# A change to a kernel

A Trainium2 kernel in Tile for eight cores. Each change is traced through the code before it is run; then its result is given, and at the end why.

## The inputs

From the reference program:

~~~python
kernel_name = 'mk_macaron_d1_jaxref_r8_27e66d'
~~~

The reference program's inputs, by name, type and shape, before any split over the cores:

~~~text
L0_attn_x: bfloat16 [8, 256, 256]
L0_attn_w_q: bfloat16 [256, 256]
L0_attn_w_k: bfloat16 [256, 256]
L0_attn_w_v: bfloat16 [256, 256]
L0_attn_w_o: bfloat16 [256, 256]
L0_attn_gate: bfloat16 [1]
L0_attn_memories: bfloat16 [4, 256, 256]
L0_attn_memory_norms: bfloat16 [4, 256]
L0_ffn_w_gate: bfloat16 [256, 64]
L0_ffn_w_shared_up: bfloat16 [256, 128]
L0_ffn_w_shared_down: bfloat16 [64, 256]
L0_ffn_w_up: bfloat16 [64, 256, 64]
L0_ffn_w_down: bfloat16 [64, 32, 256]
~~~

## The kernel

This version passes the check below. Parts that the changes do not touch are left out, as marked.

~~~python
import concourse.tile as tile
from concourse import bass, mybir
from contextlib import ExitStack
BF = mybir.dt.bfloat16
F32 = mybir.dt.float32
ACT = mybir.ActivationFunctionType
OP = mybir.AluOpType
AX = mybir.AxisListType
GROUPS = [list(range(8))]
def input_shard_spec():
    return {"L0_attn_x": (("core_a", "core_b", "hbm"), None, None)}
class K:
    def __init__(self, tc, ins, outs):
        self.turn = 0
        self.tc, self.nc, self.outs = tc, tc.nc, outs
        self.ins = {k: v[tuple(slice(None) for _ in v.shape)] for k, v in ins.items()}
    def ps(self, shape, dtype=F32, name="ps", b=None):
        if b is None:
            k, self.turn = self.turn, (self.turn + 1) % 8
        else:
            k = (self.base + b) % 8
        return self.psum.tile(shape, dtype, name=name, tag=f"b{k}")
    def mm(self, out, lhsT, rhs, start, stop=True):
        return self.nc.tensor.matmul(out, lhsT, rhs, start=start, stop=stop, skip_group_check=True)
    def loads(self):
        nc, ins = self.nc, self.ins
        W = self.wp
        self.x0 = W.tile([128, 2, 256], BF, name="x0")
        nc.sync.dma_start(out=self.x0[:], in_=ins["L0_attn_x"].flatten_outer_dims().rearrange("(t p) c -> p t c", p=128))
        self.wg = W.tile([128, 2, 64], BF, name="wg")
# ... lines 31 to 33 left out
        for q in range(8):
            if q % 2 == 0:
                t2 = W.tile([128, 8, 4, 64], BF, name=f"wu{q}")
                for a in range(2):
                    nc.sync.dma_start(out=t2[64 * a:64 * a + 64].rearrange("p e j h -> p e (j h)"), in_=up[a, :, 4 * q:4 * q + 8, :])
            self.wut.append(t2[:, 4 * (q % 2):4 * (q % 2) + 4])
            self.wu.append(W.tile([128, 4, 2, 4, 32], BF, name=f"wr{q}"))
        self.wsu = W.tile([128, 4, 128], BF, name="wsu")
        for a in range(2):
            nc.sync.dma_start(out=self.wsu[64 * a:64 * a + 64], in_=ins["L0_ffn_w_shared_up"].rearrange("(p j) e -> p j e", j=4))
        self.wsd = W.tile([128, 256], BF, name="wsd")
        nc.vector.memset(self.wsd[64:128, :], 0.0)
        nc.sync.dma_start(out=self.wsd[0:64, :], in_=ins["L0_ffn_w_shared_down"])
        down = ins["L0_ffn_w_down"].rearrange("(a q e) h c -> a (e h) q c", a=2, e=4)
        for q in range(2):
            t = W.tile([128, 2, 4, 256], BF, name=f"wd{q}")
            for a in range(2):
                nc.sync.dma_start(out=t[:, a], in_=down[a, :, 4 * q:4 * q + 4, :])
            self.wd.append(t)
        self.wn = {n: W.tile([128, 2, 256], BF, name="n" + n) for n in ("w_q", "w_k", "w_v", "w_o")}
        for n in ("w_q", "w_k", "w_v"):
            self.load_weight(n)
        self.gate = W.tile([128, 1], BF, name="gate")
        nc.sync.dma_start(out=self.gate[:], in_=ins["L0_attn_gate"].unsqueeze(0).to_broadcast([128, 1]))
        self.nrm = W.tile([4, 256], BF, name="nrm")
        nc.sync.dma_start(out=self.nrm[:], in_=ins["L0_attn_memory_norms"])
        self.mem = W.tile([128, 4, 2, 256], BF, name="mem")
    def load_weight(self, n):
        self.nc.sync.dma_start(out=self.wn[n][:], in_=self.ins["L0_attn_" + n].rearrange("(t p) c -> p t c", p=128))
    def load_attention(self):
        self.load_weight("w_o")
        self.nc.sync.dma_start(out=self.mem[:], in_=self.ins["L0_attn_memories"].rearrange("m (t p) e -> p m t e", p=128))
    def relay(self, q):
        eng = self.nc.gpsimd if q in (1, 3, 5, 6, 7) else self.nc.vector
        for v in range(2):
            eng.tensor_copy(out=self.wu[q][:, :, v], in_=self.wut[q][:, :, :, 32 * v:32 * v + 32].rearrange("p e j h -> p j e h"))
    def consts(self):
        nc, C = self.nc, self.cp
        g = nc.gpsimd
        U32 = mybir.dt.uint32
        self.junk = C.tile([128, 512], BF, name="junk")
        nc.vector.memset(self.junk[:].bitcast(U32), 0x3C003C00)
        self.pid = nc.vector.partition_id()
        self.eps = C.tile([128, 1], F32, name="eps")
        nc.vector.memset(self.eps[:], 1e-5)
        self.eps4 = C.tile([128, 1], F32, name="eps4")
        nc.vector.memset(self.eps4[:], 4e-5)
        self.neg1 = C.tile([128, 1], F32, name="neg1")
        nc.vector.memset(self.neg1[:], -1.0)
        one = C.tile([128, 128], F32, name="one")
        g.memset(one[:], 1.0)
        self.ones32 = one
        self.mean32 = C.tile([128, 128], F32, name="mean32")
        nc.vector.memset(self.mean32[:], 1.0 / 256)
        self.id32 = C.tile([128, 128], F32, name="id32")
        g.affine_select(out=self.id32[:], in_=one[:], pattern=[[-1, 128]], compare_op=OP.is_equal, fill=0.0, base=0, channel_multiplier=1)
        tri = C.tile([8, 8], BF, name="tri")
        g.affine_select(out=tri[:], in_=one[0:8, 0:8], pattern=[[1, 8]], compare_op=OP.is_gt, fill=0.0, base=0, channel_multiplier=-1)
        self.id = C.tile([128, 128], BF, name="idb")
        g.tensor_copy(out=self.id[:], in_=self.id32[:])
        self.id2 = C.tile([128, 128], BF, name="id2")
        nc.vector.tensor_scalar_mul(out=self.id2[:], in0=self.id32[:], scalar1=2.0)
        self.um = C.tile([128, 257], BF, name="um")
        g.memset(self.um[:, 128:257], 1.0)
        g.affine_select(out=self.um[:, 0:128], in_=one[:], pattern=[[1, 128]], compare_op=OP.is_gt, fill=0.0, base=0, channel_multiplier=-1)
        self.onesb = self.um[:, 256:257]
        self.tri = tri
        self.wm = C.tile([32, 2, 256], BF, name="wm")
        self.negb = C.tile([128, 128], BF, name="negb")
        nc.vector.memset(self.negb[:], -1.0)
        self.hs = C.tile([128, 256], BF, name="hs")
        nc.vector.memset(self.hs[64:128, :], 0.0)
    def consts2(self):
        nc, C = self.nc, self.cp
# ... lines 108 to 110 left out
        NEG = -1.0e9
        zero = C.tile([128, 128], BF, name="zero")
        g.memset(zero[:], 0.0)
        self.mqk = C.tile([128, 128], BF, name="mqk")
        self.mkq = C.tile([128, 128], BF, name="mkq")
        g.affine_select(out=self.mqk[:], in_=zero[:], pattern=[[-1, 128]], compare_op=OP.is_ge, fill=NEG, base=0, channel_multiplier=1)
        g.affine_select(out=self.mkq[:], in_=zero[:], pattern=[[1, 128]], compare_op=OP.is_ge, fill=NEG, base=0, channel_multiplier=-1)
        self.aug = C.tile([128, 1], F32, name="aug")
        a4 = C.tile([128, 4], F32, name="a4")
        g.affine_select(out=a4[:], in_=one[:, 0:4], pattern=[[-32, 4]], compare_op=OP.is_equal, fill=0.0, base=-16, channel_multiplier=1)
        self.a4 = a4
        self.wqp = C.tile([128, 2, 16, 32], BF, name="wqp")
        g.memset(self.wqp[:].bitcast(U32), 0)
        self.wkp = C.tile([128, 2, 16, 32], BF, name="wkp")
        g.memset(self.wkp[:].bitcast(U32), 0)
        self.negm = [C.tile([128, n, 4, 32], BF, name=f"negm{k}") for k, n in enumerate((4, 2, 2))]
        for t in self.negm:
            g.memset(t[:].bitcast(U32), 0)
        self.vaug = C.tile([128, 2, 16, 17], BF, name="vaug")
        g.memset(self.vaug[:, :, :, 16], 1.0)
    def bank(self, dtype=F32, name="b", b=None):
        return self.ps([128, 512 if dtype == F32 else 1024], dtype, name=name, b=b)[:]
    def warm(self, n):
        p = self.bank(name="wu")
        for k in range(n):
            self.mm(p, self.junk[:, 0:128], self.junk[:], start=(k == 0))
    def attn_weights(self, names, b=None):
        nc, C = self.nc, self.cp
        ps = {}
        for n in names:
            src = self.wn[n]
            q = self.bank(BF, name="wT", b=b)
            p = q[:, 0:512].rearrange("p (j c) -> p j c", j=2)
            for j in range(2):
                for t in range(2):
                    blk = src[:, t, j::2] if n != "w_o" else src[:, t, j * 128:(j + 1) * 128]
                    nc.tensor.transpose(p[:, j, t * 128:(t + 1) * 128], blk, self.id[:])
            if n == "w_v":
                self.nT = C.tile([128, 2, 4], BF, name="nT")
                self.nT32 = C.tile([128, 2, 4], F32, name="nT32")
                for t in range(2):
                    nc.tensor.transpose(q[:, 512 + 4 * t:516 + 4 * t], self.nrm[:, t * 128:(t + 1) * 128], self.id[0:4, 0:4])
                norms = q[:, 512:520].rearrange("p (t m) -> p t m", t=2)
            ps[n] = p
        def evacuate():
            for n, p in ps.items():
                if n == "w_q":
                    self.wqT = C.tile([128, 2, 256], BF, name="wqT")
                    nc.scalar.activation(out=self.wqp[:, :, :, 0:16], in_=p.rearrange("p j (h d) -> p j h d", d=16), func=ACT.Copy, scale=0.25)
                    nc.scalar.copy(out=self.wqT[:], in_=p)
                elif n == "w_k":
                    nc.scalar.copy(out=self.wkp[:, :, :, 0:16], in_=p.rearrange("p j (h d) -> p j h d", d=16))
                elif n == "w_v":
                    self.wvT = C.tile([128, 2, 256], BF, name="wvT")
                    nc.scalar.copy(out=self.wvT[:], in_=p)
                    nc.scalar.copy(out=self.nT[:], in_=norms)
                    nc.scalar.activation(out=self.nT32[:], in_=norms, func=ACT.Copy, scale=1.0 / 256)
                else:
                    self.woT = C.tile([128, 2, 256], BF, name="woT")
                    nc.scalar.copy(out=self.woT[:], in_=p)
        return evacuate
    def gates(self):
        nc, C = self.nc, self.cp
        self.g = C.tile([128, 2], F32, name="g")
        nc.scalar.activation(out=self.g[:, 0:1], in_=self.gate[:], func=ACT.Exp, scale=-1.0)
        nc.scalar.activation(out=self.g[:, 1:2], in_=self.gate[:], func=ACT.Exp, scale=1.0)
    def finish_gates(self):
        nc = self.nc
        nc.vector.tensor_reduce(out=self.aug[:], in_=self.a4[:], axis=AX.X, op=OP.add)
        nc.vector.tensor_scalar_add(out=self.g[:], in0=self.g[:], scalar1=1.0)
        nc.vector.reciprocal(out=self.g[:], in_=self.g[:])
    def stats(self, x, t):
        nc, S = self.nc, self.sp
        if t == 0:
            self.st = S.tile([128, 2, 6], F32, name="st")
            self.mv = S.tile([128, 2, 2], F32, name="mv")
            self.rs = S.tile([128, 2], F32, name="rs")
        nc.vector.bn_stats(out=self.st[:, t, :], in_=x)
        nc.vector.bn_aggr(out=self.mv[:, t, :], in_=self.st[:, t, :])
    def rstd(self, t, eps=None):
        nc = self.nc
        nc.scalar.activation(out=self.rs[:, t:t + 1], in_=self.mv[:, t, 1:2], func=ACT.Ln, bias=(eps or self.eps)[:])
        nc.scalar.activation(out=self.rs[:, t:t + 1], in_=self.rs[:, t:t + 1], func=ACT.Exp, scale=-0.5)
    def xhat(self, out, x, mv, rs, t):
        self.nc.vector.tensor_scalar(out=out, in0=x, scalar1=mv[:, t, 0:1], scalar2=rs[:, t:t + 1], op0=OP.subtract, op1=OP.mult)
    def raw_transpose(self, x, first):
        nc, S = self.nc, self.sp
        if first:
# ... lines 199 to 202 left out
            xr = S.tile([128, 2, 256], BF, name="xr")
            nc.scalar.copy(out=xr[:], in_=p[:, 0:512].rearrange("p (j c) -> p j c", j=2))
            return xr
        xr = S.tile([128, 2, 256], F32, name="xr32")
        ps = [self.bank(name="xr") for t in range(2)]
# ... lines 208 to 213 left out
    def norm_ffn(self, x):
        nc, S = self.nc, self.sp
        xnb = S.tile([128, 2, 256], BF, name="xnb")
        xT = S.tile([128, 4, 256], BF, name="xT")
        pb = [self.bank(BF, name="xTp") for t in range(2)]
        for t in range(2):
            self.xhat(xnb[:, t], x[t], self.mv, self.rs, t)
            for j in range(4):
                for a in range(2):
                    nc.tensor.transpose(pb[t][64 * a:64 * a + 64, 128 * j:128 * j + 128], xnb[:, t, j::4], self.id[:])
        for t in range(2):
            nc.scalar.copy(out=xT[:, :, t * 128:(t + 1) * 128], in_=pb[t][:, 0:512].rearrange("p (j c) -> p j c", j=4))
        self.nrs = S.tile([128, 2], F32, name="nrs")
        nc.gpsimd.tensor_scalar_mul(out=self.nrs[:], in0=self.rs[:], scalar1=-1.0)
        return xT
    def norm_attn(self, acc, x1):
        nc, S = self.nc, self.sp
        xn = [S.tile([128, 256], BF, name=f"xna{t}") for t in range(2)]
        xT = [S.tile([128, 2, 128], BF, name=f"xTa{t}") for t in range(2)]
        def hat(t):
            self.xhat(xn[t][:], acc[t], self.mv, self.rs, t)
        def half(t):
            nc.vector.tensor_scalar_mul(out=x1[:, t, :], in0=acc[t], scalar1=0.5)
        def transpose(t):
            p = self.bank(BF, name="xTp", b=7)
            for j in range(2):
                nc.tensor.transpose(p[:, 128 * j:128 * j + 128], xn[t][:, j::2], self.id[:])
            nc.scalar.copy(out=xT[t][:], in_=p[:, 0:256].rearrange("p (j c) -> p j c", j=2))
        return hat, half, transpose, xT
    def logits(self, xr, first, between=None):
        nc, S = self.nc, self.sp
        b = self.bank(name="gate")
        lg = b[:, 0:128].rearrange("p (t e) -> p t e", t=2)
        if first:
            self.ncs = self.cp.tile([128, 64], F32, name="ncs")
            for j in range(2):
                self.mm(b[:, 128:192], self.negb[:], self.wg[:, j, :], start=(j == 0))
        for t in range(2):
            for j in range(2):
                self.mm(lg[:, t, :], xr[:, j, t * 128:(t + 1) * 128] if first else xr[t][:, j, :], (self.wg if first else self.wg32)[:, j, :], start=(not first and t == 0 and j == 0))
        xT = between() if between else None
        if first:
            self.relay(0)
            self.relay(1)
            nc.vector.tensor_copy(out=self.ncs[:], in_=b[:, 128:192])
        z = S.tile([128, 2, 64], F32, name="z")
        for t in range(2):
            nc.vector.scalar_tensor_tensor(out=z[:, t, :], in0=self.ncs[:], scalar=self.mv[:, t, 0:1], in1=lg[:, t, :], op0=OP.mult, op1=OP.add)
        return (xT, z) if between else z
    def open_counts(self, li):
        allc = self.sp.tile([8, 64], BF, name=f"allc{li}")
        stack = ExitStack()
        cc = stack.enter_context(self.tc.collective(replica_groups=GROUPS, shared_outs=[allc[:]], sems=1))
        self.counts = (allc, stack, cc)
    def ffn(self, x, z, xT, li, out_dt, tail):
        nc, S = self.nc, self.sp
# ... lines 270 to 273 left out
        nrs = self.nrs
        banks = {}
        h = [S.tile([128, 2, 256], BF, name=f"h{kk}") for kk in range(8)]
        def up(kk):
            ps = [self.bank(name=f"up{a}") for a in range(2)]
            wu = self.wu[kk]
            for gv in range(2):
                for j in range(4):
                    for a in range(2):
                        r = slice(64 * a, 64 * a + 64)
                        self.mm(ps[a][:, 256 * gv:256 * gv + 256], wu[r, j, gv].rearrange("p e h -> p (e h)"), xT[r, j, :], start=(gv == 0 and j == 0), stop=(j == 3))
            banks[kk] = ps
        def silu(kk, direct=False):
            sg = S.tile([128, 2, 256], BF, name="sg", bufs=3)
            for a in range(2):
                nc.scalar.activation(out=sg[:, a], in_=banks[kk][a][:, 0:256], func=ACT.Silu)
                if direct:
                    nc.vector.tensor_mul(out=h[kk][:, a], in0=sg[:, a], in1=banks[kk][a][:, 256:512])
            if direct:
                return
            vb = S.tile([128, 2, 256], BF, name="vb", bufs=3)
            for a in range(2):
                nc.scalar.copy(out=vb[:, a], in_=banks[kk][a][:, 256:512])
            nc.vector.tensor_mul(out=h[kk][:], in0=sg[:], in1=vb[:])
        s = S.tile([128, 2, 64], F32, name="s")
        top = S.tile([128, 2, 8], F32, name="top")
        mask = S.tile([128, 2, 64], BF, name="mask")
        ws = S.tile([128, 2, 64], F32, name="ws")
        den = S.tile([128, 2], F32, name="den")
        w = S.tile([128, 2, 64], BF, name="w")
# ... lines 304 to 316 left out
        cnt = S.tile([1, 64], BF, name=f"cnt{li}")
# ... lines 318 to 341 left out
        wbs = S.tile([128, 8, 2, 256], BF, name="wbs")
# ... lines 343 to 357 left out
        pws = S.tile([32, 512], F32, name="pws")
        nc.scalar.copy(out=pws[:], in_=pw[0:32, :])
# ... lines 360 to 362 left out
        if first:
            self.relay(7)
            self.wg32 = self.cp.tile([128, 2, 64], F32, name="wg32")
            nc.gpsimd.tensor_copy(out=self.wg32[:], in_=self.wg[:])
            self.ind = self.cp.tile([8, 1], BF, name="ind")
# ... lines 368 to 372 left out
        def weigh(kk):
            nc.vector.tensor_mul(out=h[kk][:], in0=h[kk][:], in1=wbs[:, kk])
# ... lines 375 to 384 left out
        self.base = self.turn
# ... lines 386 to 395 left out
        sgs = S.tile([64, 256], BF, name="sgs")
        nc.scalar.activation(out=sgs[:], in_=sh[1][0:64, 0:256], func=ACT.Silu)
        nc.scalar.preload_act_table_set("natural_log_exp_and_others")
        if first:
# ... lines 400 to 402 left out
        if first:
            for t in range(2):
                self.mm(acc[t], self.id2[:], x[:, t, :], start=True, stop=False)
        def down(kk, t):
            for m in range(2):
                self.mm(acc[t], h[kk][:, m, t * 128:(t + 1) * 128], self.wd[kk // 4][:, m, kk % 4, :], start=(not first and kk == 0 and m == 0), stop=(kk == 7 and m == 1))
        for kk in range(4, 8):
            weigh(kk)
        y = S.tile([128, 2, 256], out_dt, name=f"y{li}")
        for t in range(2):
            for kk in range(8):
                down(kk, t)
                if kk == 2:
                    self.mm(acc[t], self.hs[:, t * 128:(t + 1) * 128], self.wsd[:], start=False, stop=False)
                if t == 1 and kk == 6 and first:
                    norm[2](0)
            if first:
                if t == 1:
                    self.attn_weights(["w_o"], 5)()
                self.stats(acc[t], t)
                self.rstd(t, self.eps4)
                if t == 0:
                    self.finish_gates()
                    norm = self.norm_attn(acc, y)
                    norm[0](0)
                    norm[1](0)
            else:
                nc.vector.scalar_tensor_tensor(out=y[:, t, :], in0=acc[t], scalar=0.5, in1=x[:, t, :], op0=OP.mult, op1=OP.add)
                tail(y, t)
        if first:
            return self.attention(norm, y)
        return acc, y
    def attention(self, norm, x1):
        nc, S = self.nc, self.sp
        hat, half, transpose, xT = norm
        ROWS = [slice(32 * j, 32 * j + 32) for j in range(4)]
        B2, B3, B4, B5, B6, B0, B1, B7 = range(8)
        q = [S.tile([128, 4, 128], BF, name=f"q{t}") for t in range(2)]
        k = [S.tile([128, 4, 128], BF, name=f"k{t}") for t in range(2)]
        qa = [S.tile([128, n, 128], BF, name=f"qa{c}") for c, n in enumerate((4, 2, 2))]
        pr = [[S.tile([128, 4, 128], BF, name=f"pr{c}{j}") for j in range(4)] for c in range(3)]
        loc = [S.tile([128, 16, 16], BF, name=f"loc{t}") for t in range(2)]
        sb, eb = {}, {}
        def project(w, t, b):
            p = self.ps([128, 4, 128], name="pj", b=b)
            for i in range(4):
                for j in range(2):
                    self.mm(p[:, i, :], w[:, j, 4 * i:4 * i + 4, :].rearrange("p a b -> p (a b)"), xT[t][:, j, :], start=(i == 0 and j == 0))
            return p
        def take(o, p, vector=False):
            if vector:
                nc.vector.tensor_scalar_add(out=o[:], in0=p[:], scalar1=self.aug[:])
            else:
                nc.scalar.activation(out=o[:], in_=p[:], func=ACT.Identity, bias=self.aug[:])
        def mask(into, c, j, b, m):
            p = self.ps([128, 4, 128], name="sc", b=b)
            into[c, j] = p
            o = p[:] if c == 0 else p[:, 1::2, :]
            n = 4 if c == 0 else 2
            self.mm(o, self.id[:], m[:].unsqueeze(1).to_broadcast([128, n, 128]), start=True, stop=False)
        def s_score(c, js):
            if c == 0:
                for i in range(4):
                    for j in js:
                        r = ROWS[j]
                        self.mm(sb[c, j][:, i, :], q[0][r, i, :], k[0][r, i, :], start=False)
                return
            for i in range(2):
                for kt in range(2):
                    for j in js:
                        r, e = ROWS[j], 2 * (c - 1) + i
                        self.mm(sb[c, j][:, 2 * i + kt, :], q[1][r, e, :], k[kt][r, e, :], start=False)
        def rowmax(c, js):
            for j in js:
                p = sb[c, j][:] if c == 0 else sb[c, j][:].rearrange("p (i a) b -> p i (a b)", i=2)
                nc.vector.tensor_reduce(out=self.negm[c][:, :, j, 16], in_=p, axis=AX.X, op=OP.max, negate=True)
        def fold(c, b):
            n = 4 if c == 0 else 2
            p = self.ps([128, n, 128], name="qa", b=b)
            self.mm(p[:], self.id[:], q[0][:] if c == 0 else q[1][:, 2 * c - 2:2 * c, :], start=True, stop=False)
            for i in range(n):
                self.mm(p[:, i, :], self.negm[c][:, i].rearrange("p a b -> p (a b)"), self.id[:], start=False)
            return lambda: nc.scalar.copy(out=qa[c][:], in_=p[:])
        def e_score(c):
            if c == 0:
                for i in range(4):
                    for j, r in enumerate(ROWS):
                        self.mm(eb[c, j][:, i, :], k[0][r, i, :], qa[0][r, i, :], start=False)
                return
            for i in range(2):
                for kt in range(2):
                    for j, r in enumerate(ROWS):
                        self.mm(eb[c, j][:, 2 * i + kt, :], k[kt][r, 2 * (c - 1) + i, :], qa[c][r, i, :], start=False)
        def exps(c, js):
            for j in js:
                nc.scalar.activation(out=pr[c][j][:], in_=eb[c, j][:], func=ACT.Exp)
        def values(c, av, start):
            n = 4 if c == 0 else 2
            for j in range(4):
                for i in range(n):
                    h = 4 * (i if c == 0 else 2 * (c - 1) + i) + j
                    for kt in range(1 if c == 0 else 2):
                        self.mm(av[:, h, :], pr[c][j][:, i if c == 0 else 2 * i + kt, :], self.vaug[:, kt, h, :], start=(start and j == 0 and i == 0 and kt == 0))
        def divide(t, av, hs):
            rs = S.tile([128, 16], F32, name=f"rsum{t}")
            n = hs.stop - hs.start
            nc.vector.reciprocal(out=rs[:, hs], in_=av[:, hs, 16])
            nc.vector.tensor_mul(out=loc[t][:, hs, :], in0=av[:, hs, 0:16], in1=rs[:, hs].unsqueeze(2).to_broadcast([128, n, 16]))
        mask(sb, 0, 0, B2, self.mqk)
        pk = project(self.wkp, 0, B5)
        take(k[0], pk)
        pq = project(self.wqp, 0, B4)
        hat(1)
        take(q[0], pq, True)
        half(1)
        mask(sb, 0, 1, B3, self.mqk)
        transpose(1)
        mask(sb, 0, 2, B6, self.mqk)
        mask(sb, 0, 3, B0, self.mqk)
        s_score(0, range(4))
        pk = project(self.wkp, 1, B7)
        take(k[1], pk)
        pq = project(self.wqp, 1, B5)
        take(q[1], pq)
        rowmax(0, range(4))
        qf = self.ps([128, 2, 256], name="qf", b=B1)
        for t in range(2):
            for m in range(2):
                for j in range(2):
                    self.mm(qf[:, m, t * 128:(t + 1) * 128], self.wqT[:, j, m * 128:(m + 1) * 128], xT[t][:, j, :], start=(t == 0 and m == 0 and j == 0))
        self.mm(qf[:], self.um[:, 129:257], self.junk[:], start=False)
        sig = S.tile([128, 2, 256], BF, name="sig")
        sums = S.tile([128, 2], F32, name="sums")
        em = S.tile([128, 2, 256], F32, name="em")
        nc.scalar.activation(out=em[:], in_=qf[:], func=ACT.Exp, bias=self.neg1[:])
        for d in range(2):
            nc.vector.scalar_tensor_tensor(out=sig[:, d, :], in0=em[:, d, :], scalar=1.0, in1=qf[:, d, :], op0=OP.min, op1=OP.max, accum_out=sums[:, d:d + 1])
        vp = self.ps([128, 2, 256], name="vpp", b=B4)
        for t in range(2):
            for j in range(2):
                self.mm(vp[:, t, :], xT[t][:, j, :], self.wvT[:, j, :], start=(t == 0 and j == 0))
        nc.scalar.activation(out=self.vaug[:, :, :, 0:16], in_=vp[:].rearrange("p t (h d) -> p t h d", d=16), func=ACT.Copy, scale=self.g[:, 1:2])
        SB = [B7, B2, B3, B5]
        for j in range(4):
            mask(sb, 1, j, SB[j], self.mqk)
        s_score(1, range(4))
        take_qa = fold(0, B6)
        take_qa()
        EB = [B0, B1, B6, B4]
        rp = self.bank(name="rp", b=B4)
        rl = rp[:, 64:68]
        for t in range(2):
            for d in range(2):
                self.mm(rp[:, 4 * t:4 * t + 4], sig[:, d, t * 128:(t + 1) * 128], self.nT[:, d, :], start=(t == 0 and d == 0))
        for d in range(2):
            self.mm(rl, sums[:, d:d + 1].to_broadcast([128, 128]), self.nT32[:, d, :], start=False)
        rowmax(1, [0])
        rec = S.tile([128, 8], F32, name="rec")
        mx = S.tile([128, 1], F32, name="mx")
        we = S.tile([128, 4], F32, name="we")
        wsum = S.tile([128, 1], F32, name="wsum")
        nc.vector.tensor_reduce(out=mx[:], in_=rl, axis=AX.X, op=OP.max, negate=True)
        nc.vector.tensor_scalar_max(out=rec[:], in0=rp[:, 0:8], scalar1=1e-6)
        nc.scalar.activation(out=we[:], in_=rl, func=ACT.Exp, bias=mx[:], accum_out=wsum[:])
        for j in range(4):
            mask(eb, 0, j, EB[j], self.mkq)
        e_score(0)
        exps(0, range(4))
        rowmax(1, [1])
        nc.vector.reciprocal(out=rec[:], in_=rec[:])
        nc.vector.reciprocal(out=wsum[:], in_=wsum[:])
        rowmax(1, [2])
        nc.vector.tensor_scalar(out=we[:], in0=we[:], scalar1=wsum[:], scalar2=self.g[:, 0:1], op0=OP.mult, op1=OP.mult)
        rowmax(1, [3])
        coef = S.tile([128, 2, 4], BF, name="coef")
        nc.vector.tensor_mul(out=coef[:], in0=rec[:].rearrange("p (t m) -> p t m", t=2), in1=we[:].unsqueeze(1).to_broadcast([128, 2, 4]))
        for js in ((0, 1), (2, 3)):
            for j in js:
                mask(sb, 2, j, SB[j], self.mqk)
            s_score(2, js)
            if js[0] == 0:
                take_qa = fold(1, B1)
                take_qa()
        EB = [B6, B4, B0, B1]
        for j in range(4):
            mask(eb, 1, j, EB[j], self.mkq)
        e_score(1)
        rowmax(2, range(4))
        exps(1, range(4))
        av0 = self.ps([128, 16, 17], name="av0", b=B7)
        values(0, av0, True)
        cpn = []
        for t in range(2):
            p = self.ps([128, 4, 128], name="cpn", b=(B2, B3)[t])
            for m in range(4):
                self.mm(p[:, m, :], coef[:, t, m:m + 1].to_broadcast([128, 128]), self.id[:], start=(m == 0))
            cpn.append(p)
        take_qa = fold(2, B5)
        take_qa()
        EB = [B6, B4, B0, B1]
        for j in range(4):
            mask(eb, 2, j, EB[j], self.mkq)
        e_score(2)
        exps(2, range(4))
        divide(0, av0, slice(0, 16))
        cb = [S.tile([128, 4, 128], BF, name=f"cb{t}") for t in range(2)]
        sgc = [S.tile([128, 2, 4, 128], BF, name=f"sgc{t}") for t in range(2)]
        av1 = self.ps([128, 16, 17], name="av1", b=B5)
        values(1, av1, True)
        for t in range(2):
            nc.vector.tensor_copy(out=cb[t][:], in_=cpn[t][:])
            for d in range(2):
                nc.vector.tensor_mul(out=sgc[t][:, d], in0=cb[t][:], in1=sig[:, d:d + 1, t * 128:(t + 1) * 128].to_broadcast([128, 4, 128]))
            if t == 0:
                divide(1, av1, slice(0, 8))
        ops = [self.bank(name="op", b=(B2, B3)[t]) for t in range(2)]
        comb = self.ps([128, 2, 2, 128], name="comb", b=B7)
        cT = [S.tile([128, 2, 128], BF, name=f"cT{t}") for t in range(2)]
        def residual(t):
            self.mm(ops[t][:, 0:256], self.id32[:], x1[:, t, :], start=True, stop=False)
            for j in range(2):
                self.mm(ops[t][:, 256 + 128 * j:384 + 128 * j], x1[:, t, j::2], self.id32[:], start=False, stop=False)
        def memory(t):
            for dt in range(2):
                for m in range(4):
                    for d in range(2):
                        self.mm(comb[:, t, dt, :], self.mem[:, m, d, dt * 128:(dt + 1) * 128], sgc[t][:, d, m, :], start=(t == 0 and dt == 0 and m == 0 and d == 0), stop=False)
        def locT(t, dt):
            self.mm(comb[:, t, dt, :], loc[t][:, 8 * dt:8 * dt + 8, :].rearrange("p a b -> p (a b)"), self.id[:], start=False)
        def output(t):
            nc.scalar.copy(out=cT[t][:], in_=comb[:, t])
            for dt in range(2):
                self.mm(ops[t][:, 0:256], cT[t][:, dt, :], self.woT[:, dt, :], start=False, stop=(dt == 1))
            for j in range(2):
                for dt in range(2):
                    self.mm(ops[t][:, 256 + 128 * j:384 + 128 * j], self.woT[:, dt, j::2], cT[t][:, dt, :], start=False, stop=(dt == 1))
        memory(0)
        residual(0)
        locT(0, 0)
        locT(0, 1)
        memory(1)
        locT(1, 0)
        output(0)
        residual(1)
        values(2, av1, False)
        divide(1, av1, slice(8, 16))
        locT(1, 1)
        self.stats(ops[0][:, 0:256], 0)
        self.rstd(0)
        output(1)
        self.stats(ops[1][:, 0:256], 1)
        xr = [S.tile([128, 2, 128], F32, name=f"xr32{t}") for t in range(2)]
        self.rstd(1)
        self.turn = (self.base + B4) % 8
        xT = self.norm_ffn([o[:, 0:256] for o in ops])
        for t in range(2):
            nc.scalar.copy(out=xr[t][:], in_=ops[t][:, 256:512].rearrange("p (j c) -> p j c", j=2))
        z = self.logits(xr, False)
        x2 = S.tile([128, 2, 256], F32, name="x2")
        for t in range(2):
            nc.scalar.copy(out=x2[:, t, :], in_=ops[t][:, 0:256])
        return x2, xT, z
    def tail(self, y, t):
        nc = self.nc
        if y is None:
            self.every = [self.sp.tile([128, 8, 256], BF, name=f"every{k}") for k in range(2)]
            self.tail_stack = ExitStack()
            self.cc = self.tail_stack.enter_context(self.tc.collective(replica_groups=GROUPS, shared_outs=[e[:] for e in self.every], sems=2))
            return
        every = self.every[t]
        inc = self.cc.remote_dma_broadcast_einops(every[:], y[:, t, :], remote_sem=self.cc.sems[t], repeat="R p f -> S p R f")
        self.incs = getattr(self, "incs", []) + [inc]
        if t == 0:
            return
        out = self.outs[0][:, :, :].rearrange("r (t p) c -> p r t c", p=128)
        for k in range(2):
            self.cc.wait_inc(self.cc.sems[k], self.incs[k], acquire=[self.every[k][:]])
        self.tail_stack.close()
        for k in range(2):
            for q in range(2):
                eng = nc.sync if q == 0 else nc.scalar
                eng.dma_start(out=out[:, 4 * q:4 * q + 4, k, :], in_=self.every[k][:, 4 * q:4 * q + 4, :])
    def body(self):
# ... lines 686 to 701 left out
    def run(self):
        tc, nc = self.tc, self.nc
        with tc.sbuf_pool(name="w", bufs=1) as self.wp, tc.sbuf_pool(name="c", bufs=1) as self.cp, \
                tc.sbuf_pool(name="s", bufs=1) as self.sp:
            with tc.manual_schedule():
                self.body()
def kernel(tc, ins, outs):
    K(tc, ins, outs).run()
~~~

## The check

Each version is built for the chip and then run in the instruction-level simulator with its race detector on. The run must end, and the outputs must be finite and agree with the reference within bounds. A version can fail by a data race, a semaphore race, a deadlock, NaN or inf, wrong values, a read of memory that it has not written, or a refusal by the build. The simulator fills memory that was never written with NaN and refuses most reads of bytes that still belong to an earlier tile. Tile gives a tile its slot at its first write; tiles of one tag take their slots in the order in which the code first writes them, while other ready work may be reordered; a deadlock over slots is found when the kernel is built. The race detector takes semaphore waits and drains, with what follows from them, as order. Queue order serves between TensorE's matmuls and transposes, except in the row-tile case below; on another engine it does not order a compute instruction's write after an earlier compute instruction's read, whatever the distance. It also counts as data races, when nothing orders them, two engines on one PSUM bank and 32-partition quadrant, reads included; two matmuls from different row tiles of one tiling mode into one bank and quadrant; and two Pool instructions in which different Q7 cores both read or both write the same 16 partitions, the cores being counted from each operand's start partition. A wait on an engine's compute instruction covers its earlier compute instructions. Most reads of SBUF or PSUM bytes last written under another tensor's name are refused, padding included.

## Change 1, to the kernel above

~~~diff
--- before.py
+++ after.py
@@ -59,7 +59,8 @@
         nc.sync.dma_start(out=self.nrm[:], in_=ins["L0_attn_memory_norms"])
         self.mem = W.tile([128, 4, 2, 256], BF, name="mem")
     def load_weight(self, n):
-        self.nc.sync.dma_start(out=self.wn[n][:], in_=self.ins["L0_attn_" + n].rearrange("(t p) c -> p t c", p=128))
+        pat = "(p t) c -> p t c" if n == "w_o" else "(t p) c -> p t c"
+        self.nc.sync.dma_start(out=self.wn[n][:], in_=self.ins["L0_attn_" + n].rearrange(pat, p=128))
     def load_attention(self):
         self.load_weight("w_o")
         self.nc.sync.dma_start(out=self.mem[:], in_=self.ins["L0_attn_memories"].rearrange("m (t p) e -> p m t e", p=128))
@@ -167,7 +168,7 @@
                     nc.scalar.activation(out=self.nT32[:], in_=norms, func=ACT.Copy, scale=1.0 / 256)
                 else:
                     self.woT = C.tile([128, 2, 256], BF, name="woT")
-                    nc.scalar.copy(out=self.woT[:], in_=p)
+                    nc.scalar.copy(out=self.woT[:].rearrange("p j (c t) -> p j t c", t=2), in_=p.rearrange("p j (t c) -> p j t c", t=2))
         return evacuate
     def gates(self):
         nc, C = self.nc, self.cp
@@ -417,6 +418,10 @@
                 if t == 1 and kk == 6 and first:
                     norm[2](0)
             if first:
+                if t == 0:
+                    pre = [self.ps([128, 4, 128], name="sc", b=k) for k in (0, 1, 4)]
+                    blocks = self.mqk[:].unsqueeze(1).to_broadcast([128, 4, 128])
+                    nc.vector.tensor_copy(out=pre[0][:], in_=blocks)
                 if t == 1:
                     self.attn_weights(["w_o"], 5)()
                 self.stats(acc[t], t)
@@ -426,18 +431,20 @@
                     norm = self.norm_attn(acc, y)
                     norm[0](0)
                     norm[1](0)
+                    for p in pre[1:]:
+                        nc.scalar.copy(out=p[:], in_=blocks)
             else:
                 nc.vector.scalar_tensor_tensor(out=y[:, t, :], in0=acc[t], scalar=0.5, in1=x[:, t, :], op0=OP.mult, op1=OP.add)
                 tail(y, t)
         if first:
-            return self.attention(norm, y)
+            return self.attention(norm, y, pre)
         return acc, y
-    def attention(self, norm, x1):
+    def attention(self, norm, x1, pre):
         nc, S = self.nc, self.sp
         hat, half, transpose, xT = norm
         ROWS = [slice(32 * j, 32 * j + 32) for j in range(4)]
         B2, B3, B4, B5, B6, B0, B1, B7 = range(8)
-        q = [S.tile([128, 4, 128], BF, name=f"q{t}") for t in range(2)]
+        q = [[S.tile([128, 2, 128], BF, name=f"q{t}{c}") for c in range(2)] for t in range(2)]
         k = [S.tile([128, 4, 128], BF, name=f"k{t}") for t in range(2)]
         qa = [S.tile([128, n, 128], BF, name=f"qa{c}") for c, n in enumerate((4, 2, 2))]
         pr = [[S.tile([128, 4, 128], BF, name=f"pr{c}{j}") for j in range(4)] for c in range(3)]
@@ -451,9 +458,9 @@
             return p
         def take(o, p, vector=False):
             if vector:
-                nc.vector.tensor_scalar_add(out=o[:], in0=p[:], scalar1=self.aug[:])
+                nc.vector.tensor_scalar_add(out=o, in0=p, scalar1=self.aug[:])
             else:
-                nc.scalar.activation(out=o[:], in_=p[:], func=ACT.Identity, bias=self.aug[:])
+                nc.scalar.activation(out=o, in_=p, func=ACT.Identity, bias=self.aug[:])
         def mask(into, c, j, b, m):
             p = self.ps([128, 4, 128], name="sc", b=b)
             into[c, j] = p
@@ -465,37 +472,42 @@
                 for i in range(4):
                     for j in js:
                         r = ROWS[j]
-                        self.mm(sb[c, j][:, i, :], q[0][r, i, :], k[0][r, i, :], start=False)
+                        self.mm(sb[c, j][:, i, :], q[0][i // 2][r, i % 2, :], k[0][r, i, :], start=False)
                 return
             for i in range(2):
                 for kt in range(2):
                     for j in js:
                         r, e = ROWS[j], 2 * (c - 1) + i
-                        self.mm(sb[c, j][:, 2 * i + kt, :], q[1][r, e, :], k[kt][r, e, :], start=False)
+                        self.mm(sb[c, j][:, 2 * i + kt, :], q[1][e // 2][r, e % 2, :], k[kt][r, e, :], start=False)
         def rowmax(c, js):
             for j in js:
                 p = sb[c, j][:] if c == 0 else sb[c, j][:].rearrange("p (i a) b -> p i (a b)", i=2)
                 nc.vector.tensor_reduce(out=self.negm[c][:, :, j, 16], in_=p, axis=AX.X, op=OP.max, negate=True)
         def fold(c, b):
             n = 4 if c == 0 else 2
-            p = self.ps([128, n, 128], name="qa", b=b)
-            self.mm(p[:], self.id[:], q[0][:] if c == 0 else q[1][:, 2 * c - 2:2 * c, :], start=True, stop=False)
+            shared = not isinstance(b, int)
+            p = b if shared else self.ps([128, n, 128], name="qa", b=b)
+            for i in range(0, n, 2):
+                self.mm(p[:, i:i + 2, :], self.id[:], q[0][i // 2][:] if c == 0 else q[1][c - 1][:], start=(i == 0 and not shared), stop=False)
             for i in range(n):
                 self.mm(p[:, i, :], self.negm[c][:, i].rearrange("p a b -> p (a b)"), self.id[:], start=False)
-            return lambda: nc.scalar.copy(out=qa[c][:], in_=p[:])
-        def e_score(c):
-            if c == 0:
-                for i in range(4):
-                    for j, r in enumerate(ROWS):
-                        self.mm(eb[c, j][:, i, :], k[0][r, i, :], qa[0][r, i, :], start=False)
-                return
-            for i in range(2):
-                for kt in range(2):
-                    for j, r in enumerate(ROWS):
-                        self.mm(eb[c, j][:, 2 * i + kt, :], k[kt][r, 2 * (c - 1) + i, :], qa[c][r, i, :], start=False)
+            return lambda: nc.scalar.copy(out=qa[c][:], in_=p[:, 0:n, :])
+        def e_score(c, js, banks=None):
+            if banks:
+                for j, b in zip(js, banks):
+                    eb[c, j] = self.ps([128, 4, 128], name="sc", b=b)
+            for i in range(4 if c == 0 else 2):
+                for kt in range(1 if c == 0 else 2):
+                    for j in js:
+                        r = ROWS[j]
+                        self.mm(eb[c, j][:, i if c == 0 else 2 * i + kt, :], k[kt][r, i if c == 0 else 2 * (c - 1) + i, :], qa[c][r, i, :], start=(banks is not None and i == 0 and kt == 0))
         def exps(c, js):
             for j in js:
                 nc.scalar.activation(out=pr[c][j][:], in_=eb[c, j][:], func=ACT.Exp)
+        def affine(c):
+            for j in range(4):
+                blk = pr[c][j][:] if c == 0 else pr[c][j][:, 1::2, :]
+                nc.gpsimd.affine_select(out=blk, in_=blk, pattern=[[0, 4 if c == 0 else 2], [1, 128]], compare_op=OP.is_ge, fill=0.0, base=0, channel_multiplier=-1)
         def values(c, av, start):
             n = 4 if c == 0 else 2
             for j in range(4):
@@ -508,22 +520,27 @@
             n = hs.stop - hs.start
             nc.vector.reciprocal(out=rs[:, hs], in_=av[:, hs, 16])
             nc.vector.tensor_mul(out=loc[t][:, hs, :], in0=av[:, hs, 0:16], in1=rs[:, hs].unsqueeze(2).to_broadcast([128, n, 16]))
-        mask(sb, 0, 0, B2, self.mqk)
+        for j in range(3):
+            sb[0, j] = pre[j]
         pk = project(self.wkp, 0, B5)
-        take(k[0], pk)
+        take(k[0][:], pk[:])
         pq = project(self.wqp, 0, B4)
         hat(1)
-        take(q[0], pq, True)
+        take(q[0][0][:], pq[:, 0:2, :], True)
+        take(q[0][1][:], pq[:, 2:4, :])
         half(1)
-        mask(sb, 0, 1, B3, self.mqk)
+        mask(sb, 0, 3, B0, self.mqk)
         transpose(1)
-        mask(sb, 0, 2, B6, self.mqk)
-        mask(sb, 0, 3, B0, self.mqk)
         s_score(0, range(4))
         pk = project(self.wkp, 1, B7)
-        take(k[1], pk)
+        take(k[1][:], pk[:])
         pq = project(self.wqp, 1, B5)
-        take(q[1], pq)
+        for c in range(2):
+            take(q[1][c][:], pq[:, 2 * c:2 * c + 2, :])
+        xhl = [[S.tile([128, 256], BF, name=f"xhl{t}{k}") for k in range(2)] for t in range(2)]
+        for t in range(2):
+            nc.gpsimd.tensor_copy(out=xhl[t][0][:], in_=x1[:, t, :])
+            nc.gpsimd.tensor_sub(out=xhl[t][1][:], in0=x1[:, t, :], in1=xhl[t][0][:])
         rowmax(0, range(4))
         qf = self.ps([128, 2, 256], name="qf", b=B1)
         for t in range(2):
@@ -537,19 +554,17 @@
         nc.scalar.activation(out=em[:], in_=qf[:], func=ACT.Exp, bias=self.neg1[:])
         for d in range(2):
             nc.vector.scalar_tensor_tensor(out=sig[:, d, :], in0=em[:, d, :], scalar=1.0, in1=qf[:, d, :], op0=OP.min, op1=OP.max, accum_out=sums[:, d:d + 1])
-        vp = self.ps([128, 2, 256], name="vpp", b=B4)
-        for t in range(2):
-            for j in range(2):
-                self.mm(vp[:, t, :], xT[t][:, j, :], self.wvT[:, j, :], start=(t == 0 and j == 0))
-        nc.scalar.activation(out=self.vaug[:, :, :, 0:16], in_=vp[:].rearrange("p t (h d) -> p t h d", d=16), func=ACT.Copy, scale=self.g[:, 1:2])
         SB = [B7, B2, B3, B5]
         for j in range(4):
             mask(sb, 1, j, SB[j], self.mqk)
         s_score(1, range(4))
-        take_qa = fold(0, B6)
-        take_qa()
-        EB = [B0, B1, B6, B4]
-        rp = self.bank(name="rp", b=B4)
+        fold(0, B6)()
+        vp = self.ps([128, 2, 256], name="vpp", b=B4)
+        for t in range(2):
+            for j in range(2):
+                self.mm(vp[:, t, :], xT[t][:, j, :], self.wvT[:, j, :], start=(t == 0 and j == 0))
+        nc.scalar.activation(out=self.vaug[:, :, :, 0:16], in_=vp[:].rearrange("p t (h d) -> p t h d", d=16), func=ACT.Copy, scale=self.g[:, 1:2])
+        rp = self.bank(name="rp", b=B1)
         rl = rp[:, 64:68]
         for t in range(2):
             for d in range(2):
@@ -564,10 +579,9 @@
         nc.vector.tensor_reduce(out=mx[:], in_=rl, axis=AX.X, op=OP.max, negate=True)
         nc.vector.tensor_scalar_max(out=rec[:], in0=rp[:, 0:8], scalar1=1e-6)
         nc.scalar.activation(out=we[:], in_=rl, func=ACT.Exp, bias=mx[:], accum_out=wsum[:])
-        for j in range(4):
-            mask(eb, 0, j, EB[j], self.mkq)
-        e_score(0)
-        exps(0, range(4))
+        e_score(0, (0, 1, 2), (B0, B6, B4))
+        e_score(0, (3,), (B1,))
+        exps(0, range(3))
         rowmax(1, [1])
         nc.vector.reciprocal(out=rec[:], in_=rec[:])
         nc.vector.reciprocal(out=wsum[:], in_=wsum[:])
@@ -576,19 +590,19 @@
         rowmax(1, [3])
         coef = S.tile([128, 2, 4], BF, name="coef")
         nc.vector.tensor_mul(out=coef[:], in0=rec[:].rearrange("p (t m) -> p t m", t=2), in1=we[:].unsqueeze(1).to_broadcast([128, 2, 4]))
-        for js in ((0, 1), (2, 3)):
-            for j in js:
-                mask(sb, 2, j, SB[j], self.mqk)
-            s_score(2, js)
-            if js[0] == 0:
-                take_qa = fold(1, B1)
-                take_qa()
-        EB = [B6, B4, B0, B1]
-        for j in range(4):
-            mask(eb, 1, j, EB[j], self.mkq)
-        e_score(1)
+        for j in (0, 1):
+            mask(sb, 2, j, SB[j], self.mqk)
+        s_score(2, (0, 1))
+        fold(1, B0)()
+        exps(0, [3])
+        affine(0)
+        for j in (2, 3):
+            mask(sb, 2, j, SB[j], self.mqk)
+        s_score(2, (2, 3))
+        e_score(1, (0, 1, 2), (B6, B4, B0))
+        e_score(1, (3,), (B1,))
         rowmax(2, range(4))
-        exps(1, range(4))
+        exps(1, range(3))
         av0 = self.ps([128, 16, 17], name="av0", b=B7)
         values(0, av0, True)
         cpn = []
@@ -597,31 +611,43 @@
             for m in range(4):
                 self.mm(p[:, m, :], coef[:, t, m:m + 1].to_broadcast([128, 128]), self.id[:], start=(m == 0))
             cpn.append(p)
-        take_qa = fold(2, B5)
-        take_qa()
+        p = self.ps([128, 4, 128], name="qa", b=B5)
+        wog = p[:, 2, :].rearrange("p (d e) -> p d e", d=2)
+        for d in range(2):
+            for t in range(2):
+                self.mm(wog[:, d, :], self.wn["w_o"][:, t, d * 128:(d + 1) * 128], self.wg[:, t, :], start=(d == 0 and t == 0))
+        fold(2, p)()
+        wogs = [S.tile([128, 2, 64], BF, name=f"wog{m}") for m in range(2)]
+        nc.vector.tensor_copy(out=wogs[0][:], in_=wog)
+        nc.vector.tensor_sub(out=wogs[1][:], in0=wog, in1=wogs[0][:])
+        exps(1, [3])
+        affine(1)
         EB = [B6, B4, B0, B1]
         for j in range(4):
             mask(eb, 2, j, EB[j], self.mkq)
-        e_score(2)
+        e_score(2, (0, 1))
+        e_score(2, (2, 3))
         exps(2, range(4))
-        divide(0, av0, slice(0, 16))
         cb = [S.tile([128, 4, 128], BF, name=f"cb{t}") for t in range(2)]
         sgc = [S.tile([128, 2, 4, 128], BF, name=f"sgc{t}") for t in range(2)]
-        av1 = self.ps([128, 16, 17], name="av1", b=B5)
-        values(1, av1, True)
-        for t in range(2):
+        av1 = self.bank(name="av1", b=B5)
+        lg = av1[:, 272:400].rearrange("p (t e) -> p t e", t=2)
+        av1 = av1[:, 0:272].rearrange("p (h d) -> p h d", d=17)
+        ops = [self.bank(name="op", b=(B2, B3)[t]) for t in range(2)]
+        comb = self.ps([128, 2, 2, 128], name="comb", b=B7)
+        cT = [S.tile([128, 2, 128], BF, name=f"cT{t}") for t in range(2)]
+        xr = [S.tile([128, 2, 128], F32, name=f"xr32{t}") for t in range(2)]
+        def spread(t):
             nc.vector.tensor_copy(out=cb[t][:], in_=cpn[t][:])
             for d in range(2):
                 nc.vector.tensor_mul(out=sgc[t][:, d], in0=cb[t][:], in1=sig[:, d:d + 1, t * 128:(t + 1) * 128].to_broadcast([128, 4, 128]))
-            if t == 0:
-                divide(1, av1, slice(0, 8))
-        ops = [self.bank(name="op", b=(B2, B3)[t]) for t in range(2)]
-        comb = self.ps([128, 2, 2, 128], name="comb", b=B7)
-        cT = [S.tile([128, 2, 128], BF, name=f"cT{t}") for t in range(2)]
         def residual(t):
-            self.mm(ops[t][:, 0:256], self.id32[:], x1[:, t, :], start=True, stop=False)
+            for m in range(2):
+                self.mm(ops[t][:, 0:256], self.id[:], xhl[t][m][:], start=(m == 0), stop=False)
             for j in range(2):
-                self.mm(ops[t][:, 256 + 128 * j:384 + 128 * j], x1[:, t, j::2], self.id32[:], start=False, stop=False)
+                for m in range(2):
+                    self.mm(ops[t][:, 256 + 128 * j:384 + 128 * j], xhl[t][m][:, j::2], self.id[:], start=False)
+            nc.scalar.copy(out=xr[t][:], in_=ops[t][:, 256:512].rearrange("p (j c) -> p j c", j=2))
         def memory(t):
             for dt in range(2):
                 for m in range(4):
@@ -629,36 +655,62 @@
                         self.mm(comb[:, t, dt, :], self.mem[:, m, d, dt * 128:(dt + 1) * 128], sgc[t][:, d, m, :], start=(t == 0 and dt == 0 and m == 0 and d == 0), stop=False)
         def locT(t, dt):
             self.mm(comb[:, t, dt, :], loc[t][:, 8 * dt:8 * dt + 8, :].rearrange("p a b -> p (a b)"), self.id[:], start=False)
+        def plain_logits(t):
+            for j in range(2):
+                self.mm(lg[:, t, :], xr[t][:, j, :], self.wg32[:, j, :], start=False, stop=False)
         def output(t):
             nc.scalar.copy(out=cT[t][:], in_=comb[:, t])
             for dt in range(2):
                 self.mm(ops[t][:, 0:256], cT[t][:, dt, :], self.woT[:, dt, :], start=False, stop=(dt == 1))
-            for j in range(2):
+        def output_logits(t):
+            for m in range(2):
                 for dt in range(2):
-                    self.mm(ops[t][:, 256 + 128 * j:384 + 128 * j], self.woT[:, dt, j::2], cT[t][:, dt, :], start=False, stop=(dt == 1))
+                    self.mm(lg[:, t, :], cT[t][:, dt, :], wogs[m][:, dt, :], start=False)
+        divide(0, av0, slice(0, 16))
+        spread(0)
+        residual(0)
         memory(0)
-        residual(0)
+        values(1, av1, True)
+        divide(1, av1, slice(0, 8))
+        spread(1)
+        residual(1)
         locT(0, 0)
         locT(0, 1)
+        plain_logits(0)
+        plain_logits(1)
         memory(1)
         locT(1, 0)
         output(0)
-        residual(1)
         values(2, av1, False)
         divide(1, av1, slice(8, 16))
         locT(1, 1)
         self.stats(ops[0][:, 0:256], 0)
         self.rstd(0)
+        output_logits(0)
         output(1)
+        output_logits(1)
+        self.turn = (self.base + B4) % 8
+        xn = [S.tile([128, 256], BF, name=f"xnb{t}") for t in range(2)]
+        xT = S.tile([128, 4, 256], BF, name="xT")
+        z = S.tile([128, 2, 64], F32, name="z")
+        x2 = S.tile([128, 2, 256], F32, name="x2")
+        self.nrs = S.tile([128, 2], F32, name="nrs")
+        def norm(t):
+            p = self.bank(BF, name="xTp")
+            self.xhat(xn[t][:], ops[t][:, 0:256], self.mv, self.rs, t)
+            for j in range(4):
+                for a in range(2):
+                    nc.tensor.transpose(p[64 * a:64 * a + 64, 128 * j:128 * j + 128], xn[t][:, j::4], self.id[:])
+            nc.scalar.copy(out=xT[:, :, t * 128:(t + 1) * 128], in_=p[:, 0:512].rearrange("p (j c) -> p j c", j=4))
+        def gate(t):
+            nc.vector.scalar_tensor_tensor(out=z[:, t, :], in0=self.ncs[:], scalar=self.mv[:, t, 0:1], in1=lg[:, t, :], op0=OP.mult, op1=OP.add)
+        norm(0)
         self.stats(ops[1][:, 0:256], 1)
-        xr = [S.tile([128, 2, 128], F32, name=f"xr32{t}") for t in range(2)]
         self.rstd(1)
-        self.turn = (self.base + B4) % 8
-        xT = self.norm_ffn([o[:, 0:256] for o in ops])
-        for t in range(2):
-            nc.scalar.copy(out=xr[t][:], in_=ops[t][:, 256:512].rearrange("p (j c) -> p j c", j=2))
-        z = self.logits(xr, False)
-        x2 = S.tile([128, 2, 256], F32, name="x2")
+        gate(0)
+        norm(1)
+        gate(1)
+        nc.gpsimd.tensor_scalar_mul(out=self.nrs[:], in0=self.rs[:], scalar1=-1.0)
         for t in range(2):
             nc.scalar.copy(out=x2[:, t, :], in_=ops[t][:, 0:256])
         return x2, xT, z
~~~

### Trace

1. Hunks, in order.
- `load_weight`: `w_o` rows go from (t p) to (p t); `woT` evacuation interleaves t back.
- `ffn`: three tiles `pre` on relative banks 0, 1, 4 (B2, B3, B6), filled with `mqk` by VectorE and ScalarE.
- `q` becomes two halves per t; `take` receives APs; `s_score` and `fold` re-index; `fold` may share a tile.
- `e_score` can open banks with `start`; `affine` masks `pr` on Pool.
- `vp` moves after `fold(0)`; `rp` moves to B1; `eb` banks are reassigned.
- `wog`/`wogs` are added beside `fold(2)` in B5; `lg` sits in `av1`'s bank, columns 272:400.
- `residual` uses bf16 pairs `xhl`; `xr` holds only the residual part.
- The norm is split per t, with `bank` starting at base+2.

2. Is `w_o` consistent? Partition p, plane t holds row 2p+t. The transpose puts it at column t*128+p. The evacuation's "(c t) -> t c" view sends that to column 2p+t, so `woT` is in natural order again. p=0,t=1 gives row 1 and column 1; p=127,t=1 gives 255. The copy writes SBUF, so the PSUM write-dtype rule does not apply.

3. Does `wog` contract matching rows? `wn["w_o"][:, t, ...]` has row 2p+t. The loading of `wg` is among the left-out lines, but `logits` pairs `xr[:, j]` with `wg[:, j]`, and the printed second-block transposes take `x1[:, t, j::2]`, that is channel 2p+j. So the planes agree. The sum over t gives (W_o).T @ wg, in [e, expert] form for `cT` as lhsT.

4. Are `pre` banks free at t=0? Lines allocating `acc` are partly left out. In the printed passing code `attn_weights(["w_o"], 5)` takes relative 5 while `acc[1]` is live, `transpose` takes 7, and `project` takes B5=3 and B4=2 before `half(1)` has read `acc[1]`. The B0 and B1 names at relative 5 and 6 fit `acc` there: 5 becomes free after `half(0)`, 6 is next used by `qf`. The place is inferred, not shown. If `acc[1]` were on 1 or 4, ScalarE would block before `rstd(1)`; nothing printed places it there.

5. Is `mqk` written before `blocks` is read? `finish_gates`, a few lines later, reads `a4`, which `consts2` makes after `mqk`; only `stats` and `rstd` lie between. So `consts2` has already been called.

6. VectorE or ScalarE seeds PSUM, then `s_score(0, ...)` uses `start=False`. The Trainium skill's PSUM page says such writes leave `has_written` alone: set bits add to the seed, clear bits overwrite it. The earlier bits come partly from left-out code. Is a lost seed fatal? `sb` feeds only `rowmax`, whose result is folded as the shift of both numerator and column 16 of `vaug`; it cancels in `divide`. An unmasked maximum is still a valid shift unless it underflows a whole row. The data are normalized rows, so a failure there is unlikely. The seed is fp32 on 4-byte words.

7. `q` halves: i=0 uses `q[0][0][r,0]`, i=2 `q[0][1][r,0]`, i=3 `q[0][1][r,1]`. For c=2, e=2,3 gives `q[1][1][r,0..1]`. `fold(0)`: i=0 with start clears the bank, i=2 finds clear bits and overwrites, then `negm` adds. VectorE and ScalarE both read `pq`'s bank; Tile serializes any same-bank pair of two engines within one tensor.

8. `e_score(0, (0,1,2), (B0, B6, B4))`: j=0 goes to B0, j=1 to B6, j=2 to B4; start only at i=0. Each bank receives one row tile. Previous contents: B0 had `sb[0,3]`, read by `rowmax(0)`; B6 had `fold(0)`, read by ScalarE; B4 had `vp`, read into `vaug`; B1 had `rp`, read for `mx`, `rec`, `we`. Every earlier row tile is behind an engine read that PE must await. For c=1: B6 and B4 follow `exps(0,[1])` and `[2]`, B0 follows `fold(1)`'s copy, B1 follows `exps(0,[3])`. No reader is emitted later than the next writer.

9. Without a mask, does causality survive? `affine` keeps query − key >= 0: pattern [1,128] on queries, multiplier −1 on keys. c=0 uses all four blocks; c=1 uses `1::2`, the kt=1 diagonal. Key 5, query 3 gives −2 and fill 0; equality keeps. c=2 keeps the `mkq` mask. `affine(1)` comes after `exps(1,[3])`; `values(1)` later. Operands are SBUF, legal for Pool, and all start at partition 0, so core partitions match.

10. `fold(2, p)`: `wog` starts the bank at d=0,t=0 in block 2; d=1 finds clear bits. The identity matmul into blocks 0:2 has start False and overwrites clear bits. The copy takes `p[:, 0:2, :]`. `wogs` reads one PSUM operand each; the second subtraction's other input is SBUF.

11. `av1` bank: 16*17=272, and `lg` spans 272:400, below 512. `values(1, av1, True)` clears once; `plain_logits(0)` follows it, overwrites, then adds j=1. `values(2)` writes heads 8..15, still clear. `output_logits` adds to set bits. `divide` reads come from the same tile and are serialized with PE.

12. `xhl`: Pool writes hi, then lo from x1−hi, after `half(1)`. `residual`: m=0 starts, m=1 adds; the 256:512 part overwrites then adds. `xr` copies it before `plain_logits`. `ops[0]` reuses B2 after `spread(0)` reads `cpn[0]`; `ops[1]` uses B3 after `spread(1)`. `comb` uses B7 after `divide(0)`.

13. The logits: x1.T·wg32 plus cT.T·(hi+lo of W_o.T·wg) equals the former full product, by linearity, with a small rounding error. `gate` adds `ncs`·mean as `logits` did.

14. Banks of the split norm: `self.turn = (self.base + B4) % 8`, B4=2, so `norm(0)` takes relative 2 and `norm(1)` takes 3, which is B5, holding `lg`. `gate(1)` reads `lg` after `norm(1)` in the code. Is that a cycle? The transposes of `norm(1)` on PE wait for release of `av1`'s tile, hence for `gate(1)` on VectorE. Before it on VectorE are `gate(0)` and `xhat(1)`; neither needs those transposes. `gate(1)` needs `lg`, whose last writer `output_logits(1)` precedes the transposes on PE. The ScalarE copy of `xT` waits on PE, and `gate(1)` does not wait on that copy. PE simply waits; other ready work may proceed, so no slot cycle closes. Only a builder demanding releases in strict global order would refuse.

15. `nrs` reads `rs` after both `rstd` calls. `xT` is rebound only after every `project`. The next block starts its turn one bank earlier, on banks whose reads are all emitted. SBUF growth is small and no total can be formed.

16. Weighing: the algebra, bits and row tiles close. The riskiest new access is `norm(1)`'s write into B5 ahead of `gate(1)`; it closes because `gate(1)` depends on nothing from those transposes. A residual doubt is a build-time slot deadlock there or on `pre`. The forecast is a pass.

Verdict before the run: it passes the check (chance of passing: 66 in 100).

### Result

The version passed the check.

## Why change 1 passed

A near version deadlocked:

~~~text
concourse.bass_interp.DeadlockException: Deadlock detected!
Tile pj_711 (needed by I-712, InstMatmult from kernel.py::24) is waiting for a slot of tag 'b4' of pool 'ps' (bufs=1); all of that tag's slots are held by sc_627.
If the tiles on a line above must be live at the same time, raise bufs= for their tag or give some of them another tag.
Core 0, ins I-713, InstMatmult from kernel.py::24 deadlocked waiting for instruction I-712, InstMatmult from kernel.py::24 to start in instruction I-713
Core 0, ins I-714, InstMatmult from kernel.py::24 deadlocked waiting for instruction I-713, InstMatmult from kernel.py::24 to start in instruction I-714
~~~

From that version to this one (the hunks that bear on the fault; 3 others are left out):

~~~diff
--- before.py
+++ after.py
@@ -147,9 +147,4 @@
                     blk = src[:, t, j::2] if n != "w_o" else src[:, t, j * 128:(j + 1) * 128]
                     nc.tensor.transpose(p[:, j, t * 128:(t + 1) * 128], blk, self.id[:])
-            if n == "w_o":
-                wog = self.bank(name="wog", b=b + 1)[:, 0:128].rearrange("p (d e) -> p d e", d=2)
-                for d in range(2):
-                    for t in range(2):
-                        self.mm(wog[:, d, :], src[:, t, d * 128:(d + 1) * 128], self.wg[:, t, :], start=(d == 0 and t == 0))
             if n == "w_v":
                 self.nT = C.tile([128, 2, 4], BF, name="nT")
@@ -428,9 +420,9 @@
             if first:
                 if t == 0:
-                    pre = [self.ps([128, 4, 128], name="sc", b=k) for k in (0, 1, 3)]
+                    pre = [self.ps([128, 4, 128], name="sc", b=k) for k in (0, 1, 4)]
                     blocks = self.mqk[:].unsqueeze(1).to_broadcast([128, 4, 128])
                     nc.vector.tensor_copy(out=pre[0][:], in_=blocks)
                 if t == 1:
-                    self.attn_weights(["w_o"], 4)()
+                    self.attn_weights(["w_o"], 5)()
                 self.stats(acc[t], t)
                 self.rstd(t, self.eps4)
@@ -619,5 +612,13 @@
                 self.mm(p[:, m, :], coef[:, t, m:m + 1].to_broadcast([128, 128]), self.id[:], start=(m == 0))
             cpn.append(p)
-        fold(2, B5)()
+        p = self.ps([128, 4, 128], name="qa", b=B5)
+        wog = p[:, 2, :].rearrange("p (d e) -> p d e", d=2)
+        for d in range(2):
+            for t in range(2):
+                self.mm(wog[:, d, :], self.wn["w_o"][:, t, d * 128:(d + 1) * 128], self.wg[:, t, :], start=(d == 0 and t == 0))
+        fold(2, p)()
+        wogs = [S.tile([128, 2, 64], BF, name=f"wog{m}") for m in range(2)]
+        nc.vector.tensor_copy(out=wogs[0][:], in_=wog)
+        nc.vector.tensor_sub(out=wogs[1][:], in0=wog, in1=wogs[0][:])
         exps(1, [3])
         affine(1)
~~~

The easiest place to break was the choice of banks for `pre`. Its tiles are first written inside `ffn` and stay live until `rowmax(0, range(4))`, because `sb[0, j] = pre[j]`. Before that, `attention` must run `project(self.wkp, 0, B5)` and `project(self.wqp, 0, B4)`, relative banks 3 and 2, on tags with one slot each (`bufs=1` in the message).

The near version wrote `for k in (0, 1, 3)`. The third tile then held relative bank 3, so the first projection could not get its slot. `s_score(0, range(4))` and the row maximum, which would free that slot, need the projected `k[0]`. The message names `pj_711` waiting on `b4`, held by `sc_627`. It prints no relative bank, but `project(self.wkp, 0, B5)` is the first request that a `pre` tile could block, so `base` was 1.

Here `for k in (0, 1, 4)` uses B2, B3 and B6, which no projection before `rowmax(0, range(4))` takes; B6 is next taken by `fold(0, B6)` after it. Since 4 is now occupied, `attn_weights(["w_o"], 5)` moved off it. `wog`, formerly at `b + 1`, now shares the later `fold(2, p)` tile. The check's text gives a tile its slot at its first write, and the message shows a tile waiting on the one that holds the slot. That the holder keeps it until its last reader is how Tile releases a tile: the release depends on all of the tile's accesses.

On a chip. No chip run of this version is shown, and a pass in the simulator leaves that open.

The trace in hindsight. The forecast was right, but its cover was partial. Step 4 tested `pre` against `acc`, a place it inferred from left-out lines, and noted that `project` takes 3 and 2 without stating that `pre` on 0, 1, 4 avoids both until `rowmax(0, range(4))`. That comparison is the deciding one. Step 16 named only "a build-time slot deadlock there or on `pre`" as a doubt and ranked the `norm(1)` write into B5 as the riskiest. The pass settles both slot doubts for this build. It also shows that the `acc` placement did not block and that any lost seed, step 6, did not push the outputs out of bounds. Steps 3 and 6 also leaned partly on left-out lines.

To carry over. When a change opens PSUM tiles earlier on single-slot tags, list every tile that requests the same tag before the early tile's last reader, and check that this reader does not depend on any of them.
